# A change to a kernel

A Trainium2 kernel in raw Bass. Each change is traced through the code before it is run; then its result is given, and at the end why.

## The kernel

This version passes the check below. Parts that the changes do not touch are left out, as marked.

~~~python
from collections import namedtuple
from contextlib import ExitStack
import concourse.bass as bass
from concourse import mybir
P = 128
WINDOW = 48
WINDOW_SHARE_BITS = 16
WINDOW_SHARE = -(-(1 << WINDOW_SHARE_BITS) // WINDOW)
TILES = 5
CHUNK = TILES * P
SLOTS = 5
ROW_PAD = SLOTS
# ... lines 13 to 15 left out
PIECE_SHARE = -(-(1 << PIECE_SHARE_BITS) // PIECE)
PICK_SLOTS = (0, 1, 2, 3, 4)
LN_EPS = 1e-5
F32 = mybir.dt.float32
F32R = mybir.dt.float32r
I32 = mybir.dt.int32
ALU = mybir.AluOpType
ACT = mybir.ActivationFunctionType
AX = mybir.AxisListType
Pick = namedtuple("Pick", "slot tile row place")
# ... lines 26 to 33 stand in the diff
Turn = namedtuple("Turn", "half offset")
def number(turn):
    return 2 * turn.half + turn.offset
def odd(turn):
    return turn.offset % 2
def step_on(turn, steps):
    return Turn(turn.half, turn.offset + steps)
def before(turn, even_count, odd_count):
    passed = even_count * ((turn.offset + 1) // 2) + odd_count * (turn.offset // 2)
    return (even_count + odd_count) * turn.half + passed
def spread(ap, count, axis):
    shape = list(ap.shape)
    shape.insert(axis, count)
    return ap.unsqueeze(axis).broadcast_to(shape)
# ... lines 48 to 52 left out
def gnn_kernel(nc, x, src_cols, src_picks, dst_cols, dst_rows, edge16, edge32, w1a, b1a, w1b_t, b1b,
               w2a, b2a, w2b, b2b, eps, out):
    N, D = x.shape
    EDGE_ROWS = edge16.shape[1]
    D_EDGE = EDGE_ROWS // TILES
    PICK_ROW = P - D
    CHUNKS = edge16.shape[0]
    H1 = b1a.shape[0]
# ... lines 61 to 64 left out
    SUMS = H1 + 1
    H2C = H2 + 1
    R_PAD = 64
    PSUM_COLS = 512
# ... lines 69 to 78 left out
    PIECES = BLOCKS // PIECE
# ... lines 80 to 83 left out
    PLACES = ITERS * PICK_ROWS
    SUM_COLS = max(N + 2 * WINDOW, P * BLOCKS)
    WIDES = 3
# ... lines 87 to 90 left out
    assert (WINDOW - 1) * WINDOW_SHARE < 1 << WINDOW_SHARE_BITS and ITERS < P and H2C <= R_PAD and BATCH * H2C <= PSUM_COLS
    assert PIECES >= 3 and STEP_GROUPS == SLOTS and LN_STEPS >= 3 and PITCH <= WINDOW
    assert PITCH * D <= PSUM_COLS and EDGE_ROWS < PICK_ROW and PIECE <= PITCH == BLOCKS - (PIECES - 1) * PIECE
    assert all(block * PIECE_SHARE >> PIECE_SHARE_BITS == block // PIECE for block in range(BLOCKS))
    assert all(end % BATCH == 0 for end in LATE_ENDS) and LATE_ENDS[-1] == BLOCKS and PAIRS * NP <= PSUM_COLS and BATCHES % OUT_PARTS == 0 and BATCH * P <= PSUM_COLS
    projected_rows = nc.dram_tensor("projected_rows", [N, H1], F32, kind="Internal").ap()
    hidden_rows = nc.dram_tensor("hidden_rows", [N, D], F32, kind="Internal").ap()
# ... lines 98 to 101 left out
    with ExitStack() as ctx:
        def sb(name, shape, dt=F32, scope=None):
            return (scope or ctx).enter_context(nc.sbuf_tensor(name, shape, dt))
        def sem(name):
            return ctx.enter_context(nc.semaphore(name))
# ... lines 107 to 112 left out
        w_edge = sb("w_edge", [P, TILES, H1])
# ... lines 114 to 123 left out
        window_i = sb("window_i", [P, WINDOW], I32)
        window_f = sb("window_f", [P, WINDOW])
# ... lines 126 to 146 left out
        edges = sb("edges", [P, 2 * SLOTS, TILES * D])
        def slots_of(parity):
            return slice(parity * SLOTS, (parity + 1) * SLOTS)
        def edge_r(k, parity):
            return edges[:, parity * SLOTS + k, :].rearrange("p (t d) -> p t d", d=D)
        def edge_t(k, parity):
            return edges[:, parity * SLOTS + k, 0:P]
        gathered = [sb(f"gathered{k}", [P, TILES, H1]) for k in range(SLOTS)]
        messages = sb("messages", [P, SLOTS * TILES, SUMS])
        message = [messages[:, k * TILES:(k + 1) * TILES, :] for k in range(SLOTS)]
        owner_in = sb("owner_in", [P, PICK_ROWS, P])
        wide_rows = [sb(f"wide_rows{s}", [P, P]) for s in range(WIDES)]
        bank = [ctx.enter_context(nc.psum_tensor(f"bank{k}", [P, PSUM_COLS], F32)) for k in range(8)]
        gathers_in = [[sem(f"gather_in{layer}_{k}") for k in range(SLOTS)] for layer in range(2)]
        bounds_in = sem("bounds_in")
        rows_in = sem("rows_in")
        opened = sem("opened")
        ramps_ready = sem("ramps_ready")
        destinations_in = sem("destinations_in")
        mean_weights_in = sem("mean_weights_in")
        late_weights_in = sem("late_weights_in")
        N_MEAN_WEIGHTS = 3
        N_LATE_WEIGHTS = 6
        far_staged = sem("far_staged")
        far_edge_in = sem("far_edge_in")
        far_multiplied = sem("far_multiplied")
        far_added = sem("far_added")
        far_moved = sem("far_moved")
        far_hot = sem("far_hot")
        far_window = sem("far_window")
        owners_out = sem("owners_out")
# ... lines 178 to 183 left out
        SCRATCH_ROWS = SCRATCH_EDGES + SLOTS * CHUNK
# ... lines 185 to 188 left out
        def carve(n):
            first = SCRATCH_ROWS + n * PLACES
            return sums[:, first:first + PLACES]
# ... lines 192 to 194 left out
        FIRST_CODES = 4
# ... lines 196 to 199 left out
        def rows_of_batch(picks, b):
            rows = [pick.row for pick in picks if pick.slot in BATCH_SLOTS[b]]
# ... lines 202 to 213 left out
        def centre(dve, step, s, blocks_of=ln_blocks):
# ... lines 215 to 220 left out
            nc.vector.tensor_tensor(hidden[0:NP, b, :], nodes[0:NP, b, :], spread(mean, D, 2),
# ... lines 222 to 227 left out
        def scale(dve, step, s, blocks_of=ln_blocks):
# ... lines 229 to 233 left out
            nc.vector.scalar_tensor_tensor(out=hidden[0:NP, b, :], in0=hidden[0:NP, b, :], scalar=0.0,
                                           in1=spread(inverse_root, D, 2), op0=ALU.max,
# ... lines 236 to 251 left out
        def segments(blocks):
            for j in range(PIECES):
                piece = piece_blocks(j)
                first, last = max(piece.start, blocks.start), min(piece.stop, blocks.stop)
                if first < last:
                    yield j, slice(first - piece.start, last - piece.start), slice(first - blocks.start, last - blocks.start)
# ... lines 258 to 269 left out
        def subtract_high(engine, blocks, high, p):
            for j, of_piece, of_step in segments(blocks):
                whole_blocks = slice(blocks.start + of_step.start, blocks.start + of_step.stop)
                last = engine.tensor_tensor(piece_of(part_low, j)[:, :, of_piece].rearrange("p f b -> p b f"),
# ... lines 274 to 283 left out
        def gathered_rows(k, row):
            flat = gathered[k][:, :, :].rearrange("p t n -> p (t n)")[:, 0:TILES * row]
            return flat.rearrange("p (t n) -> p t n", n=row)
# ... lines 287 to 292 left out
        def prepare(scope):
            squares, masked = [borrowed_steps(sums[:, 0:SCRATCH_EDGES], s) for s in range(2)], borrowed_steps(
                sums[:, 0:SCRATCH_EDGES], 2)
            w_msg = sb("w_msg", [P, GROUP, H1], scope=scope)
            w_self = sb("w_self", [P, GROUP, H2], scope=scope)
            projected = sb("projected", [P, ROW_SLOTS, GROUP, H1], scope=scope)
# ... lines 299 to 334 left out
            def moved(g):
                count = sum(by_scalar(h) == by_scalar(g) for h in range(g + 1))
                return (moved_by_scalar if by_scalar(g) else moved_by_vector), count
            def copy_projected(copy, on, g, done):
# ... lines 339 to 341 left out
                copy(projected[0:NP, g % ROW_SLOTS, :, :],
                     bank[2 + g % 2][0:NP, 0:GROUP * H1].rearrange("p (j n) -> p j n", n=H1)).then_inc(done, 1)
            with nc.Block() as block:
                @block.sync
                def _(sp):
# ... lines 347 to 357 left out
                    sp.dma_start(w1b_ext_t[0:H1, 0:H1], w1b_t).then_inc(mean_weights_in, 16)
                    sp.dma_start(w1b_ext_t[0:H1, H1:SUMS], b1b.unsqueeze(1)).then_inc(mean_weights_in, 16)
                    sp.dma_start(w2a_low[0:H1, :], w2a[D:D + H1, :]).then_inc(mean_weights_in, 16)
# ... lines 361 to 376 left out
                def _(act):
                    def copy_turned(g):
# ... lines 379 to 381 left out
                        nc.scalar.copy(hidden_t[:, g % 2, 0:NP], bank[g % 2][:, 0:NP]).then_inc(turned_copied, 1)
                    def copy_self(g):
                        act.wait_ge(self_products, g + 1)
                        nc.scalar.copy(self_part[0:NP, g * GROUP:(g + 1) * GROUP, :],
                                       bank[4 + g % 2][0:NP, 0:GROUP * H2].rearrange("p (j n) -> p j n", n=H2)
# ... lines 387 to 391 left out
                    act.dma_start(w_edge[EDGE_ROWS:EDGE_ROWS + 1, :, :], spread(b1a.unsqueeze(0), TILES, 1)
                                  ).then_inc(edge_weights_in, 16)
                    act.dma_start(w_edge[PICK_ROW:P, TILES - 1, :], w1a[0:D, :]).then_inc(edge_weights_in, 16)
# ... lines 395 to 399 left out
                    for step in range(LN_STEPS):
                        ahead = step + LEAD
                        for n, g in enumerate(groups_of(step)):
# ... lines 403 to 413 left out
                            if g == TURN_CODES_AFTER:
                                act.wait_ge(codes_turned, 2)
                                nc.scalar.copy(owner_in[0:ITERS, 0:FIRST_CODES, :].rearrange("p r e -> p (r e)"),
                                               bank[6][0:ITERS, 0:FIRST_CODES * P]).then_inc(codes_copied, 1)
                                nc.scalar.copy(owner_in[0:ITERS, FIRST_CODES:PICK_ROWS, :].rearrange("p r e -> p (r e)"),
                                               bank[7][0:ITERS, 0:(PICK_ROWS - FIRST_CODES) * P]
# ... lines 420 to 427 left out
                def _(pool):
# ... lines 429 to 437 left out
                    nc.gpsimd.iota(window_i[:, :], pattern=[[1, WINDOW]], base=0,
# ... lines 439 to 444 left out
                    pool.wait_ge(fills, 1 + WIDES)
                    nc.gpsimd.memset(w_mean[H1:SUMS, H2:H2C], 1.0).then_inc(tail_fills, 1)
                    pool.wait_ge(tail_fills, 1)
                    nc.gpsimd.memset(sums[:, SCRATCH:SUM_COLS], 0.0).then_inc(tail_fills, 1)
                    for k in range(SLOTS):
                        nc.gpsimd.memset(message[k][:, :, H1:SUMS], 1.0).then_inc(tail_fills, 1)
# ... lines 451 to 455 left out
                def _(pe):
                    pe.wait_ge(ident_ready, 1)
                    def turn(g):
# ... lines 459 to 461 left out
                        nc.tensor.transpose(bank[g % 2][:, 0:NP],
# ... lines 463 to 465 left out
                    for g in range(GROUPS):
# ... lines 467 to 474 left out
                        nc.tensor.matmul(bank[2 + g % 2][0:NP, 0:GROUP * H1], hidden_t[:, g % 2, 0:NP],
# ... lines 476 to 479 left out
                        nc.tensor.matmul(bank[4 + g % 2][0:NP, 0:GROUP * H2], hidden_t[:, g % 2, 0:NP],
                                         w_self[:, :, :].rearrange("p j n -> p (j n)"), start=True,
                                         stop=True).then_inc(self_products, 1)
                        if g == TURN_CODES_AFTER - 1:
                            pe.wait_ge(codes_ready, 1)
                            for pick in sorted(PICK_TABLE, key=lambda pick: pick.row):
                                first = pick.row < FIRST_CODES
                                to = bank[6] if first else bank[7]
                                column = (pick.row if first else pick.row - FIRST_CODES) * P
                                turn_codes = nc.tensor.transpose(to[0:ITERS, column:column + P],
                                                                 codes[:, :, pick.place], ident[:, :])
                                if pick.row in (FIRST_CODES - 1, PICK_ROWS - 1):
                                    turn_codes.then_inc(codes_turned, 1)
                @block.vector
                def _(dve):
# ... lines 495 to 523 left out
                        nc.vector.tensor_single_scalar(picked_source, picked_source, float(PIECES - 1), ALU.min
                                                       ).then_inc(division, 1)
                        dve.wait_ge(division, 10)
                        nc.vector.scalar_tensor_tensor(out=whole.bitcast(F32), in0=rest, scalar=float(PIECES),
                                                       in1=picked_source, op0=ALU.mult, op1=ALU.add
                                                       ).then_inc(codes_ready, 1)
                    def place():
                        nc.vector.scalar_tensor_tensor(out=places[:, :, :].rearrange("p i r -> p (i r)"),
                                                       in0=picked_source, scalar=float(-PIECE), in1=block_of,
                                                       op0=ALU.mult, op1=ALU.add).then_inc(places_ready, 1)
# ... lines 534 to 540 stand in the diff
                    for step in range(LEAD):
                        dve.wait_ge(x_in[step], ROWS_MOVED)
                        centre(dve, step, norm)
                    for step in range(LEAD):
                        add_squares(dve, squares[step % 2], step, norm)
                        scale(dve, step, norm)
                    for step in range(LN_STEPS):
                        ahead = step + LEAD
                        for n, g in enumerate(groups_of(step)):
                            if ahead < LN_STEPS and n == 0:
# ... lines 551 to 574 left out
        def sum_near_windows(layer, scope):
            width, row, table = (SUMS, H1, projected_rows) if layer == 0 else (2 * D, D, hidden_rows)
# ... lines 577 to 583 left out
            hot = sem(f"hot{layer}")
            windows = sem(f"windows{layer}")
            summed = sem(f"summed{layer}")
            picks = LAYER_PICKS[layer]
            PICKS = [len(some) for some in picks]
            ROUND = sum(PICKS)
# ... lines 590 to 593 left out
            halves_summed = sem(f"halves_summed{layer}")
# ... lines 595 to 597 left out
            picks_copied = sem("picks_copied") if layer == 0 else None
# ... lines 599 to 608 left out
            if layer:
# ... lines 610 to 617 left out
                onehot_r = sb("onehot_r", [P, SLOTS, TILES, WINDOW], F32R, scope=scope)
            owner_hot = sb(f"owner_hot{layer}", [P, PIECES * PICKS[1] * P], F32R, scope=scope)
            hot_cols, placed_cols = SLOTS * TILES * WINDOW, 2 * PITCH * D
            if layer == 0:
# ... lines 622 to 624 left out
                onehots = flat[:, 0:hot_cols].rearrange("p (k t w) -> p k t w", k=SLOTS, w=WINDOW)
                onehot = [onehots[:, k, :, :] for k in range(SLOTS)]
                placed_flat = flat[:, hot_cols:hot_cols + placed_cols]
            else:
                onehot = [onehot_r[:, k, :, :] for k in range(SLOTS)]
# ... lines 630 to 632 left out
            def owners_of(turn):
                return owner_homes[odd(turn) if layer else 0]
            def wait_for_owners(act, turn):
                if layer == 0:
                    act.wait_ge(owners_in[0][0], 16 * number(turn) + 16)
                else:
                    act.wait_ge(owners_in[1][odd(turn)], 16 * (turn.half + turn.offset // 2) + 16)
            placed_halves = placed_flat.rearrange("p (s f b) -> p s f b", s=2, f=D)
            placed_rows = [placed_halves[:, half, :, :] for half in range(2)]
            def batch_hot(b, parity):
                first = PIECES * P * sum(pick.slot < BATCH_SLOTS[b][0] for pick in picks[1])
                rows = rows_of_batch(picks[parity], b)
                return owner_hot[0:NP, first:first + PIECES * P * (rows.stop - rows.start)]
            def pick_hot(pick, j, parity):
                b = BATCH_OF_SLOT[pick.slot]
                hots = batch_hot(b, parity).rearrange("p (j s e) -> p j s e", j=PIECES, e=P)
                return hots[:, j, pick.row - rows_of_batch(picks[parity], b).start, :]
            if layer == 0:
# ... lines 651 to 657 stand in the diff
            window_banks = (3, 4)
            summands = width if layer == 0 else SUMMANDS
            def summand(k, t):
                return message[k][:, t, 0:width] if layer == 0 else message_parts[:, k, t, :]
            def window_home(k, turn):
                return window_banks[(odd(turn) + k) % 2]
            placed_home = [n % 2 for n in range(ROUND)]
            ramp = {home: bank[home][:, PSUM_COLS - WINDOW:PSUM_COLS] for home in window_banks}
            GEN_STEP = (0, 1, 3) if layer == 0 else (0, 2, 4)
            piece_order = [PIECES - 1, *range(PIECES - 1)]
            products_of_a_pick = [(j, part) for j in piece_order for part in (part_high, part_low)]
            def picks_of(k, turn):
                return [n for n, pick in enumerate(picks[odd(turn)]) if pick.slot == k]
            def tiles_in(k, parity):
                return TILES - sum(pick.slot == k for pick in picks[parity])
            def picks_before(turn):
                return before(turn, *PICKS)
            def place_in_round(n, turn):
                return n + (PICKS[0] if odd(turn) else 0)
            def out_blocks(part):
                return slice(part * BLOCKS // OUT_PARTS, (part + 1) * BLOCKS // OUT_PARTS)
            def picks_ahead(k, turn):
# ... lines 680 to 689 stand in the diff
            HALVES = (ITERS - 1) // 2
            with nc.Block(no_gpsimd_drain=True) as block:
                @block.sync
                def _(sp):
                    def exchange_bounds():
                        sp.wait_ge(bounds_ready, 2)
                        sp.dma_start(base_line, low[0:ITERS, :]).then_inc(bounds_out, 16)
                        sp.dma_start(base_rows, low_i[0:ITERS, :]).then_inc(bounds_out, 16)
                        sp.dma_start(far_rows, far_n[0:ITERS, :]).then_inc(bounds_out, 16)
                        sp.wait_ge(bounds_out, 48)
# ... lines 700 to 705 left out
                    if layer == 0:
                        sp.dma_start(edges[0:EDGE_ROWS, slots_of(0), 0:P],
                                     edge16[0:SLOTS, :, :].rearrange("k d e -> d k e")).then_inc(edge_in, 16)
                    else:
                        sp.dma_start(edges[:, slots_of(0), :],
# ... lines 711 to 730 left out
                    else:
                        def load_second_next(turn):
                            i = number(turn)
                            sp.wait_ge(squares_up, NBATCHES * i + NBATCHES)
                            load_owners(i + 2, owners_of(turn), owners_in[1][odd(turn)])
# ... lines 736 to 743 left out
                                      lambda rows: nodes[rows, out_blocks(part), :], stored)
                        sp.wait_ge(stored, ROWS_MOVED * OUT_PARTS)
                @block.gpsimd
                def _(pool):
                    def gathers(k, turn, first=False):
                        i = number(turn)
                        pool.wait_ge(rectified, SLOTS * i + (k + 1))
                        if not first:
                            pool.wait_ge(indexed, i)
                            pool.wait_ge(pieces_summed, picks_before(turn) + (ROUND + picks_ahead(k, turn)))
# ... lines 754 to 760 stand in the diff
                                bass.IndirectOffsetOnAxis(ap=index(k, odd(turn))[:, t:t + 1], axis=0)
                            ).then_inc(gather_in[k], 16)
                    for k in range(SLOTS):
                        gathers(k, FIRST, first=True)
                    with pool.Fori(0, HALVES) as half:
                        for offset in (1, 2):
                            for k in range(SLOTS):
                                gathers(k, Turn(half, offset))
                @block.tensor
                def _(pe):
                    def sum_pieces(n, turn):
                        pick, home = picks[odd(turn)][n], place_in_round(n, turn)
                        pe.wait_ge(owners_hot[BATCH_OF_SLOT[pick.slot]], number(turn) + 1)
                        pe.wait_ge(pieces_placed, picks_before(turn) + (n + ROUND + 1 - since(pick_home, home)))
                        for m, (j, part) in enumerate(products_of_a_pick):
                            rows = piece_of(part, j)
                            last = nc.tensor.matmul(
                                bank[pick_home[home]][:, 0:PITCH * D].rearrange(
                                    "p (f b) -> p f b", b=PITCH)[:, :, 0:rows.shape[2]],
                                pick_hot(pick, j, odd(turn)), rows,
                                start=(m == 0), stop=(m == len(products_of_a_pick) - 1))
                            if m == len(products_of_a_pick) // 2 - 1:
                                last.then_inc(halves_summed, 1)
                        last.then_inc(pieces_summed, 1)
                    def turn_pick(n, turn):
                        pe.wait_ge(picked, picks_before(turn) + (n + ROUND + 1))
                        pe.wait_ge(picks_copied, picks_before(turn) + (n + ROUND))
                        nc.tensor.transpose(bank[7][:, 0:P], wide_rows[wide_home[place_in_round(n, turn)]][:, :],
                                            ident[:, :]).then_inc(picks_turned, 1)
# ... lines 790 to 797 stand in the diff
                                         start=True, stop=True).then_inc(multiplied, 1)
                    def scatter(k, turn):
                        i = number(turn)
                        pe.wait_ge(rectified, SLOTS * i + (k + SLOTS + 1))
                        pe.wait_ge(hot, SLOTS * i + (k + 1))
                        pe.wait_ge(summed, SLOTS * i + (k + SLOTS + 1 - len(window_banks)))
                        for t in range(TILES):
                            last = nc.tensor.matmul(bank[window_home(k, turn)][0:summands, 0:WINDOW],
                                                    summand(k, t), onehot[k][:, t, :],
                                                    start=(t == 0), stop=(t == TILES - 1))
                        last.then_inc(windows, 1)
                    def chunks(turn, first=False, last=False):
                        for k in range(SLOTS):
                            if not (last and k + LOOK >= SLOTS):
                                later, slot = at(turn, k + LOOK)
                                for n in picks_of(slot, later):
                                    sum_pieces(n, later)
                            if layer == 0 and not (last and k + 1 >= SLOTS):
                                later, slot = at(turn, k + 1)
                                edge_products(slot, later)
                            if layer == 0 and not (last and k + 2 >= SLOTS):
                                later, slot = at(turn, k + 2)
                                for n in picks_of(slot, later):
                                    turn_pick(n, later)
                            if not (first and k == 0):
                                earlier, slot = at(turn, k - 1)
                                scatter(slot, earlier)
                    pe.sem_inc(windows, SLOTS)
                    pe.wait_ge(ramps_ready, (layer + 1) * len(ramp))
                    pe.sem_inc(pieces_summed, ROUND)
                    if layer == 0:
                        pe.sem_inc(multiplied, SLOTS)
                        pe.sem_inc(picks_turned, ROUND)
                        pe.wait_ge(mean_weights_in, 16 * N_MEAN_WEIGHTS)
                        nc.tensor.matmul(bank[window_banks[1]][0:SUMS, 0:H2], w1b_ext_t[0:H1, :], w2a_low[0:H1, :],
                                         start=True, stop=True).then_inc(w_mean_made, 1)
                    for k in range(LOOK):
                        for n in picks_of(k, FIRST):
                            sum_pieces(n, FIRST)
                    if layer == 0:
                        for k in range(2):
                            for n in picks_of(k, FIRST):
# ... lines 840 to 842 left out
                    chunks(FIRST, first=True)
# ... lines 844 to 849 left out
                    if layer:
                        pe.wait_ge(summed, SLOTS * ITERS + SLOTS)
                        for q in range(BATCHES):
                            if q >= len(bank):
                                pe.wait_ge(joined, q - len(bank) + 1)
                            for j in range(BATCH):
                                last = nc.tensor.transpose(bank[q % len(bank)][0:NP, j * P:(j + 1) * P],
# ... lines 857 to 859 left out
                def _(act):
                    def make_hots(b, turn):
                        i, past = number(turn), step_on(turn, -1)
                        used = [n for k in BATCH_SLOTS[b] for n in picks_of(k, past)]
                        wait_for_owners(act, turn)
                        act.wait_ge(pieces_summed, picks_before(past) + (ROUND + used[-1] + 1))
                        whole_batch = batch_hot(b, odd(turn))
                        hots = whole_batch.rearrange("p (j e) -> p j e", j=PIECES)
                        rows = owners_of(turn)[0:NP, rows_of_batch(picks[odd(turn)], b), :].rearrange("p r e -> p (r e)")
# ... lines 869 to 873 left out
                        nc.scalar.activation(whole_batch, whole_batch.bitcast(F32), ACT.Relu, bias=1.0,
                                             scale=-1.0).then_inc(owners_hot[b], 1)
                    def copy_pick(n, turn):
                        act.wait_ge(picks_turned, picks_before(turn) + (n + ROUND + 1))
                        slot = picks[odd(turn)][n].slot
                        act.wait_ge(multiplied, SLOTS * number(turn) + (slot + 1))
                        nc.scalar.copy(edge_t(slot, odd(turn))[PICK_ROW:P, :], bank[7][PICK_ROW:P, 0:P]
                                       ).then_inc(picks_copied, 1)
                    def rectify(k, turn):
                        i = number(turn)
                        act.wait_ge(windows, SLOTS * i + (k + 1))
                        if layer:
                            act.wait_ge(rows_split, SLOTS * i + (k + 1))
                            nc.scalar.activation(message_parts[:, k, :, 0:2 * D], message[k][:, :, 0:2 * D],
                                                 ACT.Relu).then_inc(rectified, 1)
                        else:
# ... lines 890 to 898 stand in the diff
                        i, slots = number(turn), slots_of(odd(turn))
                        if layer == 0:
                            act.dma_start(edges[0:EDGE_ROWS, slots, 0:P],
                                          edge16[bass.ds(SLOTS * i, SLOTS), :, :].rearrange("k d e -> d k e")
                                          ).then_inc(edge_in, 16)
                        else:
                            act.dma_start(edges[:, slots, :],
                                          edge32[bass.ds(SLOTS * i, SLOTS), :, :, :].rearrange("k p t d -> p k (t d)")
                                          ).then_inc(edge_in, 16)
                    def chunks(turn, last=False):
                        for k in range(SLOTS):
# ... lines 910 to 912 left out
                            if layer == 0 and not (last and k + 2 >= SLOTS):
                                later, slot = at(turn, k + 2)
                                for n in picks_of(slot, later):
# ... lines 916 to 921 left out
                    if layer == 0:
                        act.sem_inc(picks_copied, ROUND)
# ... lines 924 to 929 left out
                        for k in range(2):
                            for n in picks_of(k, FIRST):
# ... lines 932 to 942 left out
                def _(dve):
# ... lines 944 to 964 left out
                    def find_offsets():
                        dve.wait_ge(bounds_in, 48)
                        dve.wait_ge(destinations_in, 16)
                        nc.vector.tensor_tensor(offsets, destinations[:, :, :],
                                                spread(base_all[:, :], TILES, 2), ALU.subtract).then_inc(offset_ready, 1)
                        dve.wait_ge(offset_ready, 1)
                    def finish_preparation():
# ... lines 972 to 974 left out
                        nc.vector.tensor_tensor(self_part[0:NP, :, :], self_part[0:NP, :, :],
                                                spread(bias_self[0:NP, :], BLOCKS, 1), ALU.add)
                        dve.wait_ge(farthest, 1)
                        nc.vector.tensor_copy(far_flag[:, :], far_max[:, :])
                    def select(n, turn):
                        pick, place = picks[odd(turn)][n], place_in_round(n, turn)
                        placed = placed_rows[placed_home[place]]
                        done = picks_before(turn)
                        dve.wait_ge(pieces_summed, done + (n + ROUND + 1))
                        dve.wait_ge(picked, done + (n + ROUND + 1 - since(placed_home, place)))
                        dve.wait_ge(laid_out, 2 * number(turn) + 2)
                        nc.vector.scalar_tensor_tensor(
                            out=placed[:, :, :], in0=spread(window_f[:, 0:PITCH], D, 1),
                            scalar=places_now[:, odd(turn), pick.place:pick.place + 1],
                            in1=bank[pick_home[place]][:, 0:PITCH * D].rearrange("p (f b) -> p f b", f=D),
                            op0=ALU.is_equal, op1=ALU.mult).then_inc(pieces_placed, 1)
                        dve.wait_ge(pieces_placed, done + (n + ROUND + 1))
                        if layer == 0:
                            dve.wait_ge(picks_turned, done + (n + ROUND + 1 - since(wide_home, place)))
                            rows = wide_rows[wide_home[place]][:, PICK_ROW:P]
                        else:
                            dve.wait_ge(rectified, SLOTS * number(turn) + (pick.slot + 1))
                            rows = gathered_rows(pick.slot, row)[:, pick.tile, :]
                        nc.vector.tensor_reduce(rows, placed[:, :, :], AX.X, ALU.add).then_inc(picked, 1)
                    def mark(k, turn):
                        i = number(turn)
                        dve.wait_ge(windows, SLOTS * i + (k + 1))
                        dve.wait_ge(laid_out, 2 * i + 2)
                        nc.vector.tensor_tensor(
                            onehot[k][:, :, :], spread(ramp[window_home(k, turn)], TILES, 1),
                            spread(offsets_now[:, odd(turn), k, :], WINDOW, 2), ALU.is_equal).then_inc(hot, 1)
                    def add_edges(k, turn):
                        i, counts = number(turn), [16 * tiles_in(k, parity) for parity in range(2)]
                        dve.wait_ge(gather_in[k], before(turn, *counts) + counts[odd(turn)])
                        if layer == 0:
                            dve.wait_ge(multiplied, SLOTS * i + (k + SLOTS + 1))
                            tiles = tiles_in(k, odd(turn))
                            other = bank[edge_home[k]][:, 0:tiles * H1].rearrange("p (t n) -> p t n", n=H1)
                        else:
                            dve.wait_ge(edge_in, 16 * i + 16)
                            dve.wait_ge(picked, picks_before(turn) + (picks_of(k, turn)[-1] + ROUND + 1))
                            tiles = TILES
                            other = edge_r(k, odd(turn))
                        rows = gathered_rows(k, row)[:, 0:tiles, :]
                        nc.vector.tensor_tensor(rows, rows, other, ALU.add).then_inc(added, 1)
                    def split_rows(k, turn):
                        i = number(turn)
                        rows = gathered_rows(k, row)
                        high, low_rest = message[k][:, :, 0:D], message[k][:, :, D:2 * D]
# ... lines 1024 to 1029 left out
                    def window_base(k, turn):
                        return dve.value_load(bases[0:1, bass.ds(ROW_PAD * number(turn) + k, 1)], min_val=0,
                                              max_val=N - 1)
                    def add_window(k, turn, base):
                        i = number(turn)
                        dve.wait_ge(windows, SLOTS * i + (k + SLOTS + 1))
                        dve.wait_ge(summed, SLOTS * i + (k + SLOTS))
                        nc.vector.tensor_tensor(sums[0:width, bass.ds(base, WINDOW)],
                                                sums[0:width, bass.ds(base, WINDOW)],
                                                bank[window_home(k, turn)][0:width, 0:WINDOW],
                                                ALU.add).then_inc(summed, 1)
                    def lay_out(turn):
                        i, parity = number(turn), odd(turn)
                        nc.vector.tensor_copy(offsets_now[:, parity, :, :], offsets[:, bass.ds(SLOTS * i, SLOTS), :]
                                              ).then_inc(laid_out, 1)
                        nc.vector.tensor_copy(places_now[:, parity, :],
                                              places[:, bass.ds(i, 1), :].rearrange("p o r -> p (o r)")
                                              ).then_inc(laid_out, 1)
                    def next_indices(turn):
                        nc.vector.tensor_copy(indices[:, odd(turn), :, :],
                                              sources[:, bass.ds(SLOTS * number(turn), SLOTS), :]).then_inc(indexed, 1)
# ... lines 1051 to 1069 stand in the diff
                                    select(n, later)
                    for home in ramp:
                        nc.vector.tensor_copy(ramp[home], window_f[:, :]).then_inc(ramps_ready, 1)
                    dve.sem_inc(added, SLOTS)
                    dve.sem_inc(summed, SLOTS)
                    dve.sem_inc(pieces_placed, ROUND)
                    dve.sem_inc(picked, ROUND)
                    if layer == 0:
                        find_extremes()
                        find_bounds()
                    else:
                        nc.vector.scalar_tensor_tensor(out=nodes[0:NP, :, :], in0=hidden[0:NP, :, :],
                                                       scalar=one_eps[0:NP, 0:1], in1=nodes[0:NP, :, :],
                                                       op0=ALU.mult, op1=ALU.add).then_inc(hidden_read, 1)
                        nc.vector.memset(message_parts[:, :, :, 2 * D:SUMMANDS].bitcast(F32), 0.0)
                    if layer == 0:
                        dve.wait_ge(w_mean_made, 1)
                        nc.vector.tensor_copy(w_mean[0:SUMS, 0:H2], bank[window_banks[1]][0:SUMS, 0:H2]
# ... lines 1088 to 1090 left out
                    for k in range(SELECT):
                        for n in picks_of(k, FIRST):
# ... lines 1093 to 1095 left out
                    chunks(FIRST, first=True)
# ... lines 1097 to 1106 left out
                    def join(q, half, done):
                        b = slice(q * BATCH, (q + 1) * BATCH)
                        turned_rows = bank[q % len(bank)][0:NP, 0:BATCH * P].rearrange("p (b n) -> p b n", n=P)
# ... lines 1110 to 1119 left out
        def sum_far_windows(layer):
            width, row, table = (SUMS, H1, projected_rows) if layer == 0 else (D, D, hidden_rows)
            staged, edge_in, multiplied = far_staged, far_edge_in, far_multiplied
            gather_in = gathers_in[0]
            near = [TILES - sum(pick.slot == k for pick in LAYER_PICKS[0][0]) for k in range(SLOTS)]
            gathers_done = [16 * ITERS * (near[k] + TILES * layer) for k in range(SLOTS)]
            far_onehot = messages[:, TILES:2 * TILES, 0:WINDOW]
            added, moved, hot, window = far_added, far_moved, far_hot, far_window
# ... lines 1128 to 1131 left out
            def chunk_messages(i, k):
                chunk = SLOTS * i + k
                with nc.Block() as block:
# ... lines 1135 to 1145 left out
                    def _(pool):
                        pool.wait_ge(staged, 16)
                        for t in range(TILES):
                            pool.indirect_dma_start(
                                gathered_rows(0, row)[:, t, :], None, table,
# ... lines 1151 to 1153 left out
                    def _(pe):
                        if layer == 0:
                            pe.wait_ge(edge_in, 16)
                            nc.tensor.matmul(bank[0][:, 0:TILES * H1], edge_t(0, 0)[0:EDGE_ROWS + 1, :],
# ... lines 1158 to 1160 left out
                    def _(act):
                        act.wait_ge(added, 1)
                        nc.scalar.activation(message[0][:, :, 0:row], gathered_rows(0, row), ACT.Relu)
                    @block.vector
                    def _(dve):
# ... lines 1166 to 1168 left out
                        if layer == 0:
                            dve.wait_ge(multiplied, 1)
                            other = bank[0][:, 0:TILES * H1].rearrange("p (t n) -> p t n", n=H1)
# ... lines 1172 to 1174 left out
                        nc.vector.tensor_tensor(gathered_rows(0, row), gathered_rows(0, row), other,
                                                ALU.add).then_inc(added, 1)
                clear(staged, edge_in, multiplied, added)
            def add_window(base, w):
                with nc.Block() as block:
                    @block.vector
                    def _(dve):
                        nc.vector.tensor_scalar(far_offset[:, :], far_offset[:, :], float(-WINDOW), None,
                                                ALU.add).then_inc(moved, 1)
                        dve.wait_ge(moved, 1)
                        nc.vector.tensor_tensor(far_onehot, spread(window_f[:, :], TILES, 1),
                                                spread(far_offset[:, :], WINDOW, 2), ALU.is_equal).then_inc(hot, 1)
                        dve.wait_ge(window, 1)
                        first = nc.s_assert_within(base + w * WINDOW, 0, N - 1 + WINDOW)
                        nc.vector.tensor_tensor(sums[0:width, bass.ds(first, WINDOW)],
                                                sums[0:width, bass.ds(first, WINDOW)],
                                                bank[3][0:width, 0:WINDOW], ALU.add)
                    @block.tensor
                    def _(pe):
                        pe.wait_ge(hot, 1)
                        for t in range(TILES):
                            last = nc.tensor.matmul(bank[3][0:width, 0:WINDOW], message[0][:, t, 0:width],
                                                    far_onehot[:, t, :], start=(t == 0), stop=(t == TILES - 1))
                        last.then_inc(window, 1)
                clear(moved, hot, window)
            some = nc.values_load(far_flag[0:1, 0:1], min_val=0, max_val=N)
            with nc.If(some > 0):
                with nc.Fori(0, ITERS) as i:
                    for k in range(SLOTS):
                        chunk_messages(i, k)
                        base = nc.values_load(bases[0:1, bass.ds(ROW_PAD * i + k, 1)], min_val=0, max_val=N - 1)
                        last = nc.values_load(fars[0:1, bass.ds(ROW_PAD * i + k, 1)], min_val=0,
                                              max_val=(N - 1) // WINDOW)
# ... lines 1208 to 1216 left out
        def update_nodes(scope):
            inverse = sb("inverse", [P, 2, BATCH], scope=scope)
            update = sb("update", [P, AHEAD, BATCH, R_PAD], scope=scope)
# ... lines 1220 to 1250 left out
            with nc.Block(no_gpsimd_drain=True) as block:
                @block.tensor
                def _(pe):
                    def mean(q):
                        if q >= AHEAD:
                            pe.wait_ge(scaled, q - AHEAD + 1)
                        for j in range(BATCH):
                            last = nc.tensor.matmul(bank[q % AHEAD][0:NP, j * P:(j + 1) * P],
# ... lines 1259 to 1261 left out
                    def turn(q):
# ... lines 1263 to 1267 left out
                        for j in range(PAIRS):
                            last = nc.tensor.transpose(
                                bank[TURN + q % 2][:, j * NP:(j + 1) * NP],
# ... lines 1271 to 1276 left out
                    for q in range(BATCHES):
# ... lines 1278 to 1282 left out
                        for j in range(PAIRS):
                            last = nc.tensor.matmul(bank[OUTPUT + q % 2][0:NP, j * P:(j + 1) * P],
# ... lines 1285 to 1291 left out
                def _(act):
                    def rectify(q):
                        act.wait_ge(shifted, q + 1)
                        nc.scalar.activation(update[0:NP, q % AHEAD, :, 0:H2], update[0:NP, q % AHEAD, :, 0:H2],
                                             ACT.Relu).then_inc(updates, 1)
                    def clear_sums(q):
                        act.wait_ge(means, q + 1)
                        nc.scalar.copy(sums[0:2 * D, 0:N].rearrange("f (p b) -> f p b", b=BLOCKS)[:, :, blocks(q)],
                                       spread(zero_col[0:2 * D, 0:1].broadcast_to([2 * D, NP]), BATCH, 2))
# ... lines 1301 to 1306 left out
                    for q in range(BATCHES):
# ... lines 1308 to 1312 left out
                        nc.scalar.copy(update_t[:, q % 2, :, 0:NP],
                                       bank[TURN + q % 2][:, 0:PAIRS * NP].rearrange("p (j n) -> p j n", n=NP)
# ... lines 1315 to 1327 left out
                def _(dve):
                    def first_layer(q):
                        s = q % AHEAD
                        dve.wait_ge(means, q + 1)
                        view = bank[s][0:NP, 0:BATCH * P].rearrange("p (b n) -> p b n", n=P)
# ... lines 1333 to 1339 left out
                        nc.vector.tensor_tensor(update[0:NP, s, :, 0:H2], view[:, :, 0:H2],
                                                spread(inverse[0:NP, 1, :], H2, 2), ALU.mult).then_inc(scaled, 1)
# ... lines 1342 to 1356 left out
                    for q in range(BATCHES):
# ... lines 1358 to 1361 left out
                        nc.vector.tensor_tensor(by_pair, by_pair,
                                                bank[OUTPUT + q % 2][0:NP, 0:PAIRS * P].rearrange(
# ... lines 1364 to 1435 left out
~~~

## The check

Each version is built for the chip and then run in the instruction-level simulator with its race detector on. The run must end, and the outputs must be finite and agree with the reference within bounds. A version can fail by a data race, a semaphore race, a deadlock, NaN or inf, wrong values, a read of memory that it has not written, or a refusal by the build. The simulator fills memory that was never written with NaN and refuses most reads of bytes that still belong to an earlier tile.

## Change 1, to the kernel above

~~~diff
--- before.py
+++ after.py
@@ -26,8 +26,7 @@
 PICK_TABLE = (Pick(0, 4, 1, 0), Pick(1, 4, 2, 1), Pick(1, 3, 0, 5), Pick(2, 4, 3, 2), Pick(3, 4, 4, 3),
               Pick(3, 3, 5, 6), Pick(4, 4, 6, 4))
 PICK_ROWS = len(PICK_TABLE)
-WHOLE_SLOT = 2
-LAYER_PICKS = ((tuple(pick for pick in PICK_TABLE if pick.tile == TILES - 1 and pick.slot != WHOLE_SLOT),) * 2,
+LAYER_PICKS = ((tuple(pick for pick in PICK_TABLE if pick.tile == TILES - 1),) * 2,
                (PICK_TABLE, PICK_TABLE))
 BATCH_SLOTS = ((0, 1), (2, 3), (4,))
 BATCH_OF_SLOT = (0, 0, 1, 1, 2)
@@ -534,7 +533,6 @@
                     nc.vector.memset(ln_eps[:, :], LN_EPS).then_inc(ln_eps_ready, 1)
                     nc.vector.memset(zero_col[:, :], 0.0)
                     nc.vector.memset(edges[64:PICK_ROW, :, 0:P], 1.0)
-                    nc.vector.memset(edges[PICK_ROW:P, WHOLE_SLOT:2 * SLOTS:SLOTS, 0:P], 0.0)
                     dve.wait_ge(counted, 2)
                     nc.vector.tensor_copy(window_f[:, :], window_i[:, :])
                     nc.vector.tensor_scalar(minus_piece[:, :], piece_i[:, :], -1.0, None, ALU.mult)
@@ -651,7 +649,7 @@
                 LOOK, SELECT = 3, 3
                 edge_home = [k % 3 for k in range(SLOTS)]
                 pick_home = [5 + n % 2 for n in range(ROUND)]
-                wide_home = [n % WIDES for n in range(ROUND)]
+                wide_home = [0, 1, 2, 0, 1] * 2
             else:
                 LOOK, SELECT = 2, 1
                 pick_home = [0, 1, 2, 5, 6, 7, 0, 1, 2, 5, 6, 7, 2, 5]
@@ -680,10 +678,6 @@
                 if layer == 0:
                     return sum(pick.slot < k - 1 for pick in picks[odd(turn)]) - (k == 0)
                 return sum(pick.slot < k for pick in picks[odd(turn)])
-            def halves_ahead(k, turn):
-                if layer == 0:
-                    return sum(pick.slot < k for pick in picks[odd(turn)])
-                return picks_ahead(k, turn) + 1
             def at(turn, k):
                 return step_on(turn, k // SLOTS), k % SLOTS
             FIRST, BEFORE_LAST, LAST = Turn(0, 0), Turn(0, ITERS - 2), Turn(0, ITERS - 1)
@@ -754,7 +748,7 @@
                         pool.sem_inc(opened, 1)
                         for t in range(tiles_in(k, odd(turn))):
                             if t == tiles_in(k, odd(turn)) // 2 and not first:
-                                pool.wait_ge(halves_summed, picks_before(turn) + halves_ahead(k, turn))
+                                pool.wait_ge(halves_summed, picks_before(turn) + (picks_ahead(k, turn) + 1))
                                 pool.sem_inc(opened, 1)
                             pool.indirect_dma_start(
                                 gathered_rows(k, row)[:, t, :], None, table,
@@ -790,8 +784,7 @@
                     def edge_products(k, turn):
                         i = number(turn)
                         pe.wait_ge(edge_in, 16 * i + 16)
-                        for n in picks_of(k, turn):
-                            pe.wait_ge(picks_copied, picks_before(turn) + (n + ROUND + 1))
+                        pe.wait_ge(picks_copied, picks_before(turn) + (picks_of(k, turn)[0] + ROUND + 1))
                         pe.wait_ge(rectified, SLOTS * i + (k + SLOTS + 1 - since(edge_home, k)))
                         nc.tensor.matmul(bank[edge_home[k]][:, 0:TILES * H1], edge_t(k, odd(turn)),
                                          w_edge[:, :, :].rearrange("p t n -> p (t n)"),
@@ -890,9 +883,8 @@
                             act.wait_ge(added, SLOTS * i + (k + SLOTS + 1))
                             tiles = tiles_in(k, odd(turn))
                             act.wait_ge(multiplied, SLOTS * i + (k + SLOTS + 1))
-                            if tiles < TILES:
-                                nc.scalar.activation(message[k][:, TILES - 1, 0:row],
-                                                     bank[edge_home[k]][:, (TILES - 1) * H1:TILES * H1], ACT.Relu)
+                            nc.scalar.activation(message[k][:, TILES - 1, 0:row],
+                                                 bank[edge_home[k]][:, (TILES - 1) * H1:TILES * H1], ACT.Relu)
                             nc.scalar.activation(message[k][:, 0:tiles, 0:row], gathered_rows(k, row)[:, 0:tiles, :],
                                                  ACT.Relu).then_inc(rectified, 1)
                     def load_edges(turn):
@@ -1051,19 +1043,17 @@
                     def chunks(turn, first=False, last=False):
                         if not last:
                             next_indices(step_on(turn, 1))
-                            if layer == 0 and not first:
-                                dve.wait_ge(hot, SLOTS * number(turn))
                             lay_out(step_on(turn, 1))
                         for k in range(SLOTS):
                             earlier, slot = at(turn, k - 2)
                             closes = not (first and k < 2)
                             base = window_base(slot, earlier) if closes else None
+                            mark(k, turn)
                             add_edges(k, turn)
                             if layer:
                                 split_rows(k, turn)
                             if closes:
                                 add_window(slot, earlier, base)
-                            mark(k, turn)
                             if not (last and k + SELECT >= SLOTS):
                                 later, slot = at(turn, k + SELECT)
                                 for n in picks_of(slot, later):
~~~

### Trace

1. Hunks in order.
   - `LAYER_PICKS`: layer 0 takes slots 0 to 4 (five picks per turn), so `PICKS` = [5, 5] and `ROUND` = 10. It touches `owner_hot0`, `tiles_in`, the pick counters and the pick homes.
   - The zero memset of `edges[PICK_ROW:P, WHOLE_SLOT:2 * SLOTS:SLOTS, 0:P]` is removed (slots 2 and 7).
   - `wide_home` becomes `[0, 1, 2, 0, 1] * 2`.
   - `halves_ahead` is removed; its wait uses `picks_ahead(k, turn) + 1`.
   - `edge_products` waits once on `picks_copied`, for pick `[0]`.
   - `rectify` always does the tile 4 activation from `bank[edge_home[k]]`.
   - DVE `chunks`: the `hot` wait before `lay_out` goes, and `mark` moves ahead of `add_edges` and `add_window`. It touches `ramp` in banks 3 and 4, `onehot`, `offsets_now`, `hot`.

2. Pick table. Tile 4 entries are slots 0, 1, 2, 3, 4 with rows 1, 2, 3, 4, 6. Batch rows are {1, 2}, {3, 4}, {6}, each contiguous, so slices from `rows_of_batch` are sound. `owner_hot0` is declared with `PIECES * PICKS[1] * P` columns and grows by one pick. `batch_hot` starts at 0, 2 and 4 picks; the last ends at 5, inside the tensor. The growth is PIECES * 512 bytes per partition; the sum for layer 0 cannot be formed since sizes are left out.

3. Does slot 2 of `edges` lose its initialisation? Rows PICK_ROW:P of slots 2 and 7 are now written by `copy_pick` before use: `edge_products(2, turn)` waits `picks_copied >= picks_before(turn) + (2 + 10 + 1)`, the copy of that pick, with `act.sem_inc(picks_copied, ROUND)` as the base of 10. Each slot has exactly one layer 0 pick, so `[0]` equals the old loop. That closes it.

4. `wide_home` over ten places is 0,1,2,0,1,0,1,2,0,1. Place 5 shares row buffer 0 with place 3, distance 2; place 0 shares it with place 8 of the last round, distance 2; place 7 with place 2, distance 5. `n % 3` would have put places 9 and 0 side by side on 0. `select` waits `picks_turned` less `since(wide_home, place)`, so the earlier transpose has read the buffer. Can that wait hang? `select` for slot 0 of turn 1 runs at DVE trip 2 and wants the transpose of pick 3, issued at PE trip 1, which wants `picked` for pick 3 (DVE trip 0) and the copy of pick 2. Nothing later than trip 2 of the DVE is required.

5. `halves_summed`, layer 0: old values for k = 0..4 with five picks would be 0, 1, 2, 3, 4. New: `sum(pick.slot < k - 1) - (k == 0) + 1` gives 0-1+1 = 0, then 1, 2, 3, 4. Layer 1 is `picks_ahead + 1` either way. The values agree.

6. `rectify`: `tiles` is 4 for every slot, so the old branch would always be taken. Its read of the edge bank follows `multiplied >= SLOTS * i + (k + SLOTS + 1)`, and the bank is reused by PE only after `rectified`, which the following activation increments.

7. The removed `hot` wait. `lay_out(turn+1)` overwrites `offsets_now` of the parity that `mark(4, turn-1)` read. After that mark the DVE now also runs `select` for slot 2 of the next turn (4 + 3 = 7), which waits for its own increment of `pieces_placed`. The DVE queue is strict FIFO, so a later instruction's awaited completion covers the mark. The old version had no pick in slot 2, hence its wait. Layer 1 selects slot 0 at k = 4 in the same manner. Closed by `dve.wait_ge(pieces_placed, done + (n + ROUND + 1))`.

8. Now the moved `mark`. Numbering chunks s = 5i + k, `window_home` is bank 3 for even s and bank 4 for odd s, across turns too, since five is odd. `mark(s)` reads `ramp[window_home(k, turn)]`, columns 464 to 511 of that bank on all 128 partitions. `scatter(s-2)` writes columns 0 to 47 of the same bank on partitions 0 to summands-1. Does anything make `scatter(s-2)` finish before `mark(s)`?
   Formerly `add_window(s-2)` stood in front, with `dve.wait_ge(windows, SLOTS * i + (k + SLOTS + 1))`, met only when `scatter(s-2)` was complete. Now `mark(s)` carries just `windows >= SLOTS * i + (k + 1)`; with the initial increment of 5 that means `scatter(s-5)`.

9. First trips, layer 0. s = 0 and 1: no earlier scatter in the bank, apart from the `w_mean` matmul in bank 4, whose DVE copy waits `w_mean_made`. At s = 2 `mark(2)` reads bank 3, with `windows >= 3` already met by the initial 5. Preceding DVE waits: `add_edges(1)` wants the gather and `multiplied` for chunk 1; trip 1's `select` for slot 4 wants `sum_pieces` of slot 4. In PE `chunks(FIRST)`, trip 1 issues `sum_pieces` for slot 4, `edge_products(2)`, the transpose for slot 3, and only then `scatter(0)`. So `pieces_summed` for slot 4 does not cover `scatter(0)`. `picks_turned` asked there is for an older pick, also before it. `scatter(0)` itself waits `hot >= 1`, `rectified >= 6`, and `summed >= 4`, none of which involves `mark(2)`.

10. A middle trip, s: the last `windows` wait on the DVE before `mark(s)` is in `add_window(s-3)`, covering `scatter(s-3)`, in the other bank. The `select` of trip s-1 is for chunk s+2, summed at PE trip s-1 ahead of `scatter(s-2)`. Unordered again. Layer 1: LOOK = 2, SELECT = 1, so trip s-1 selects chunk s, summed at PE trip s-2, ahead of `scatter(s-3)`; same gap. The last turn has fewer selects, hence fewer waits.

11. Do disjoint columns excuse it? The Trainium skill's PSUM page says a TensorE write and a VectorE read on one bank and 32-partition quadrant collide whether bytes overlap or not, and must be guarded by bank. Quadrant 0 is in both accesses. So `mark(2)` against `scatter(0)` in bank 3 is an unguarded pair.

12. Could `mark` first hang? Its `windows` wait is on `scatter(s-5)`, whose consumers precede it, and `laid_out >= 2i + 2` is met by the previous turn's `lay_out`. No cycle. `onehot[k]` reuse is covered by that same `windows` wait.

13. Weighing: pick count, homes, halves and copies all hold. The fault is the moved `mark`: nothing orders its PSUM read after `scatter(s-2)`'s write to the same bank, first at chunk 2 of layer 0. Values would stay correct byte for byte in a simulator without collisions, so the forecast is a race report of the bank kind, with the unformed space sum a lesser risk.

Verdict before the run: it fails with a data race (chance of passing: 12 in 100).

### Result

The version failed with a data race.

~~~text
PsumBankConflict: PSUM bank conflict (core 0): DVE READ(bank3) and the earlier PE WRITE(bank3) both use PSUM bank 3, partitions 0-31, and nothing orders them: the earlier instruction is PE instruction #165 and engine DVE is only synchronized with PE instructions through #158.
Prior Instruction I-1283 :  PE Matmult out=[dt.float32@bank3_set:[[512, 97], [1, 48]]] in=[dt.float32@hidden_set+192:[[3200, 128], [1, 48]], dt.float32@messages_set+388:[[2425, 128], [1, 97]]] start_tensor_calc=False stop_tensor_calc=True tile_size=(128, 128) tile_position=(0, 0)  update:S[windows0]++1
Current Instruction I-2491 : DVE TensorTensor wait:S[laid_out0]>=2 out=[dt.float32@hidden_set+480:[[3200, 128], [1, 240]]] in=[dt.float32@bank3_set+464:[[512, 128], [0, 5], [1, 48]], dt.float32@offsets_now_set+10:[[50, 128], [1, 5], [0, 48]]] op=AluOpType.is_equal  update:S[hot0]++1
~~~

## Trying a fix

Steps 8 and 9 found it: PE #165 is the tile 4 matmul of `scatter(0)`, the DVE is synchronized only through #158, and offsets +480 and +10 identify `mark(2)`. The repair must put `add_window`'s `windows` wait ahead of `mark`; restoring that order does so for both layers.

~~~diff
--- before.py
+++ after.py
@@ -1049,5 +1049,4 @@
                             closes = not (first and k < 2)
                             base = window_base(slot, earlier) if closes else None
-                            mark(k, turn)
                             add_edges(k, turn)
                             if layer:
@@ -1055,4 +1054,5 @@
                             if closes:
                                 add_window(slot, earlier, base)
+                            mark(k, turn)
                             if not (last and k + SELECT >= SLOTS):
                                 later, slot = at(turn, k + SELECT)
~~~

From chunk 2 on, `add_window` waits for the scatter two chunks back before `mark` reads that bank. The unguarded `lay_out` still follows a `select` behind the last `mark`, as layer 1 already did. The extra pick is kept, and the build reached the simulator, so its space fits. The order is that of the passing kernel, so no new wait cycle arises. What remains is a hidden fault in the five-pick counters or homes, some of whose users are left out. Chance of passing: 89 in 100.

The patched version passed the check.

The pass confirms that `mark` behind `add_window` removes the bank race; the patched version was not run on a chip. The patch cures the fault, since the wait for the scatter two chunks back again precedes the read of the ramp. It gives up one part of the change, the early `mark`. Restoring the order is not the only repair, although the text before the run says that the wait in `add_window` must come first: a wait in `mark` itself for `windows >= SLOTS * i + (k + SLOTS - 1)` would also order the read after the scatter two chunks back; that version was not run. The change's other hunks passed together, and none is proven alone.

## Why change 1 failed

The deciding rule is in the Trainium skill's PSUM page: a TensorE write and a VectorE read of one bank and quadrant must be ordered, even at disjoint columns. Before the change, the `windows` wait in `add_window`, which stood ahead of `mark`, protected the read as a side effect. On a chip, accesses that overlap in time raise `PSUM_COLLISION`, and the read mostly returns wrong data; not run.

The trace in hindsight. The forecast was right, and steps 8 and 9 decided it.

The patched version leaves the five picks, `wide_home`, the `halves_summed` count, the single `picks_copied` wait and the dropped `hot` wait as change 1 made them. So the points of steps 2 to 7 and the unformed space sum are settled for this check. The failing run stopped before step 10's middle-trip and layer 1 pairs. Step 13's remark on values in a simulator without collisions was not run.

To carry over. When an instruction that reads PSUM is moved ahead of one whose semaphore wait also covered it, recount the waits that still stand before it, its own included, against the TensorE writes to that bank and quadrant, even when the columns are disjoint.
